# Macaron block: two gated feed-forwards around causal rotary attention with relative positions

A Trainium2 kernel in raw Bass, and a series of changes to it. Each change is traced through the code, then its result is given.

A Python model of the engines turns named steps into one list `order`; each engine's block walks that list and issues only its own steps, and counting semaphores order the data between engines. Feed-forward passes rotate through three `hidden` banks, with a tanh-based gate and operands split into high and low parts. Attention runs 44 tasks per sequence: TensorE writes negated scores into a `work` bank, VectorE adds a window of relative scores and mask and takes the minimum, and ScalarE exponentiates and sums into `denom`. Five of every eleven tasks are "lent": their exponentials go to `lent_p`, and GpSimd makes the low half of the probabilities. `recip_wide` multiplies 1/`denom` by `carried`, which undoes `SCALE` for the tasks that are not lent.

## The inputs

The reference program's inputs, by name, type and shape:

~~~text
L0_attn_x: float32 [8, 512, 128]
L0_attn_w_q: float32 [128, 128]
L0_attn_w_k: float32 [128, 128]
L0_attn_w_v: float32 [128, 128]
L0_attn_w_o: float32 [128, 128]
L0_attn_rel_emb: float32 [65, 8]
L0_ffn_Wg: float32 [8, 128, 512]
L0_ffn_Wu: float32 [8, 128, 512]
L0_ffn_Wd: float32 [8, 512, 128]
~~~

## The kernel

This version passes the check below. Parts that the changes do not touch are left out, as marked.

~~~python
import concourse.bass as bass
from concourse import mybir
from collections import defaultdict
from contextlib import ExitStack
import math
def macaron_kernel(nc, x_d, wg_d, wu_d, wd_d, watt_d, wo_d, rel_g_d, rel_g0_d, rel_c_d, rel_c0_d,
                   rel_k0_d, rel_v0_d, cos_d, sin_d, window_d, ident_d, lanes_d, rows_d, out_d):
    F32 = mybir.dt.float32
    F32R = mybir.dt.float32r
    F16 = mybir.dt.float16
    BF16 = mybir.dt.bfloat16
    ALU = mybir.AluOpType
    ACT = mybir.ActivationFunctionType
    AX = mybir.AxisListType
    P = 128
    B, L, D = x_d.shape
    E, _, F = wg_d.shape
    FC = F // P
    CH = E * FC
    NT = L // P
    H = 16
    DH = D // H
    R = 32
    HQ = 4
    HG = H // HQ
    W = P + R
    TILE = P * W
    NU = H * NT
    NQ = HG * NT
    QSCALE = -float(DH) ** -0.5
    EPS = 1e-5
    HI, LO = 0, 1
    HB = 3
    XB = 5
    WB = 3
    VB = 3
    TB = 6
    PB = 4
    SCALE = 2.0 ** 14
    VS = 3
    SPLITS = 5
    RELP = 9
    WQ, WQS, WK, WKS, WV = range(5)
    PASSES = (("A", 0), ("A", 1), ("A", 2), ("A", 3), ("B", 0), ("A", 4), ("B", 1), ("A", 5), ("B", 2),
              ("A", 6), ("B", 3), ("A", 7), ("B", 4), ("B", 5), ("B", 6), ("B", 7))
    NP = len(PASSES)
    PASS_OF = {what: p for p, what in enumerate(PASSES)}
    PART = 3 * CH
    UNITS_FROM, UNITS_TO = 146, 1406
    HEADS = (4, 2, 1, 1)
    TASKS = [(g, i, a) for g in range(HG) for i in range(NT) for a in range(0, HQ, HEADS[i])]
    NK = len(TASKS)
    GK = NK // HG
# ... lines 54 to 58 left out
    def first_of(quad):
        return quad // NT * GK + (0, 1, 3, 7)[quad % NT]
    def last_of(quad):
        return quad // NT * GK + (0, 2, 6, 10)[quad % NT]
    def task_of(quad, a):
        return first_of(quad) + a // HEADS[quad % NT]
    def lent(k):
        return k % GK in (2, 4, 6, 8, 10)
    def quad_of(k):
        return NT * (k // GK) + TASKS[k % NK][1]
    steps = {}
    LATE = 4.5
    LANDS = {"PE": 0.35, "ACT": 0.35, "DVE": 0.35, "POOL": 0.35, "SP": 2.6}
    def step(engine, takes, time, name, arg, *after, lands=None):
        before = ()
        if name in ("p_lo", "p_lent"):
            before = [(name, arg - 1), (name, arg - 2)]
        elif isinstance(arg, int):
            before = [(name, arg - 1)]
        elif isinstance(arg[0], int):
            before = [(name, (arg[0], arg[1] - 1) if arg[1] else (arg[0] - 1, PARTS[name] - 1))]
        steps[name, arg] = (engine, takes, LANDS[engine] if lands is None else lands, time,
                            [what for what in after if what[1] is not None], [what for what in before if what in steps])
    PARTS = {"split_hi": 3, "split_lo": 3, "project": 4, "rotate": 4, "qk_hi": 2, "qk_lo": 2, "qk_store": 2}
    def back(n, by):
        return n - by if n >= by else None
    def lower(k):
        return ("p_lent" if lent(k) else "p_lo"), k
    def done_with(k):
        return ("", None) if k is None else ("exp", k) if lent(k) else ("p_lo", k)
    def wide(columns):
        return 0.07 + columns / 960
    def act_wide(columns):
        return 0.05 + columns / 1200
# ... lines 93 to 123 left out
    def layer_norm(time, what, *after):
        into = PASS_OF["A", what[1]] + 2 if what[0] == "ln2" else PASS_OF["A" if what[0] == "ln1" else "B", what[1]]
        before = [("up", CH * (into - 1) - 1 if into >= 2 else None)]
        if what[0] != "ln2" and into >= 2 and PASSES[into - 2][0] == "A":
            before += [("project", (PASSES[into - 2][1], 3)), ("project_v", PASSES[into - 2][1])]
        step("DVE", 1.3, time, "ln_stats", what, *after, *before)
        step("POOL", 1.3, time, "ln_rstd", what, ("ln_stats", what))
        step("DVE", 0.1, time, "ln_shift", what, ("ln_rstd", what))
        step("ACT", 0.7, time, "ln_scaled", what, ("ln_shift", what))
        step("PE", 0.44, time, "ln_turned", what, ("ln_scaled", what))
        step("ACT", act_wide(L), time, "ln_hi", what, ("ln_turned", what))
        step("DVE", wide(L), time, "ln_lo", what, ("ln_hi", what))
    for p, (kind, t) in enumerate(PASSES):
# ... lines 137 to 140 left out
        if kind == "B":
            step("SP", 0.2, end, "store", t, ("sum", p))
            if t + XB < B:
                step("SP", 0.2, end, "load_x", t + XB, ("store", t))
            continue
        layer_norm(end, ("ln2", t), ("sum", p))
        for w in range(4):
            at = end + 12 + 8 * (w // 2)
            step("PE", 0.695, at, "project", (t, w), ("ln_lo", ("ln2", t)),
                 *([("project", (t, w - 1)), ("rotate", (t, w - 1))] if w else []),
                 *([("qk_store", (t, 0))] if w == 2 else []), *([("qk_store", (t - 1, 1))] if w == 0 and t else []))
            step("DVE", wide(L) + w % 2 * 1.05, at, "rotate", (t, w), ("project", (t, w)))
        step("PE", 0.9, end + 24, "project_v", t, ("ln_lo", ("ln2", t)))
        step("DVE", wide(L), end + 24, "v_add", t, ("project_v", t), ("v_split", SPLITS * t - 1 if t else None))
        for i in range(SPLITS):
            step("POOL", 1.25, end + 26 + 3 * i, "v_split", SPLITS * t + i, ("v_add", t),
                 ("values", NT * HG * (t - 1) - 1 if t >= 2 else None))
        for i in range(2):
            at = end + 15 + 8 * i
            step("ACT", act_wide(L), at, "qk_hi", (t, i), ("rotate", (t, 2 * i + 1)))
            step("POOL", 1.25, at, "qk_lo", (t, i), ("qk_hi", (t, i)))
            step("SP", 0.6, at, "qk_store", (t, i), ("qk_lo", (t, i)),
                 (("load_q", "load_k")[i], HG * (t + 1 - VB) - 1 if t >= VB else None), lands=4.5)
    for t in range(B):
        for g in range(HG):
            gg = HG * t + g
            first = due[GK * gg]
            step("SP", 0.3, first - 28, "load_q", gg, ("qk_store", (t, 0)), ("qrel", back(gg, 2)),
                 ("q_pad", NT * (gg - 1) - 1 if gg >= 2 else None), lands=LATE + 1)
            step("SP", 0.3, first - 14, "load_k", gg, ("qk_store", (t, 1)),
                 ("scores", GK * (gg - 1) - 1 if gg >= 2 else None), lands=LATE + 1)
            step("PE", 0.45, first - 22, "qrel", gg, ("load_q", gg))
            step("ACT", act_wide(L), first - 21, "qrel_copy", gg, ("qrel", gg), ("qrel_store", back(gg, 1)))
            step("SP", 0.5, first - 20, "qrel_store", gg, ("qrel_copy", gg),
                 ("load_window", NT * (gg - 1) - 1 if gg >= 2 else None), lands=LATE)
            for i in range(NT):
                quad = NT * gg + i
                begin = due[first_of(quad)]
                step("SP", 0.47, max(begin - 13, first - 13), "load_window", quad, ("qrel_store", gg),
                     ("prepare_lo", 5), ("near", last_of(quad - WB) if quad >= WB else None), lands=LATE)
                step("POOL", 1.0, begin - 6, "q_pad", quad, ("load_q", gg),
                     ("scores", last_of(quad - 2) if quad >= 2 else None))
                step("PE", 0.2 + 0.11 * (i + 1), due[last_of(quad)] + 8, "values", quad, ("values", back(quad, 1)),
                     ("p_turn", last_of(quad)), ("v_split", SPLITS * (t + 1) - 1), ("scale", gg - 1 if i == 0 and gg else None))
                step("SP", 0.5, due[last_of(quad)] + 5, "load_band", quad, ("store_band", last_of(quad)),
                     ("store_band", last_of(quad) - 1 if i else None), ("band_turn", back(gg, 1)),
                     ("load_band", back(quad, 1)), lands=LATE)
            at = due[last_of(NT * gg + NT - 1)] + 12
            step("SP", 1.8, at, "band_turn", gg, ("load_band", NT * gg + NT - 1), ("band_values", back(gg, 1)), lands=LATE)
            step("PE", 0.47, at, "band_values", gg, ("band_turn", gg), ("values", NT * gg))
            step("DVE", 0.1, at - 8, "recip", gg, ("exp", GK * (gg + 1) - 1), ("recip_wide", back(gg, 2)))
            step("POOL", 1.25, at - 7, "recip_wide", gg, ("recip", gg), ("outproj", back(gg, 1)))
            step("PE", 0.44, at - 4, "recip_turned", gg, ("recip_wide", gg))
            step("ACT", act_wide(L), at - 4, "recip_copy", gg, ("recip_turned", gg), ("outproj", back(gg, 1)))
            step("DVE", wide(L), at, "scale", gg, ("recip_copy", gg), ("band_values", gg), ("values", NT * gg + NT - 1))
            step("PE", 0.9, at, "outproj", gg, ("scale", gg))
            step("DVE", wide(L), at, "attention_sum", gg, ("outproj", gg))
        for k in range(NK * t, NK * (t + 1)):
            g, i, a = TASKS[k % NK]
            quad, columns = quad_of(k), HEADS[i] * (i + 1) * P
            step("PE", 0.01 * HEADS[i] + columns / 2350, due[k], "scores", k, ("q_pad", quad),
                 ("load_k", quad // NT), done_with(back(k, 2)))
            step("DVE", wide(HEADS[i] * (P if i == 0 else W)), due[k] + 0.5, "near", k, ("scores", k),
                 ("load_window", quad))
# ... lines 205 to 222 left out
    BANKS = 3
    TAKES = {"scores": ("bank", "done_with"), "qrel": ("bank", "qrel_copy"), "recip_turned": ("bank", "recip_copy"),
# ... lines 225 to 227 left out
    GIVES = defaultdict(list)
# ... lines 229 to 240 left out
    def opened(key):
        engine, _, _, time, after, _ = steps[key]
        ready[key] = max([0.0] + [given[what] for what in after])
        open_steps[engine].append((time, key))
# ... lines 245 to 278 left out
    LN = {arg: m + 1 for m, arg in enumerate(arg for name, arg in order if name == "ln_stats")}
# ... lines 280 to 285 left out
    zwin_h = nc.dram_tensor("rel_window_scratch", [2 * NQ * TILE], F32, kind="Internal")
    pwin_h = nc.dram_tensor("prob_window_scratch", [2 * NQ * 2 * TILE], F16, kind="Internal")
    q_h = nc.dram_tensor("q_scratch", [VB * 4 * P * L], F32, kind="Internal")
    k_h = nc.dram_tensor("k_scratch", [VB * 4 * P * L], F32, kind="Internal")
    zwin_t, pwin_t, q_t, k_t = (h.ap().tensor for h in (zwin_h, pwin_h, q_h, k_h))
    ctx = ExitStack()
    with ctx:
        def sb(name, shape, dt=F32):
            return ctx.enter_context(nc.sbuf_tensor(name, shape, dt))
        def pb(name, shape):
            return ctx.enter_context(nc.psum_tensor(name, shape, F32))
        def sem(name):
            return ctx.enter_context(nc.semaphore(name))
# ... lines 299 to 430 left out
        def task(k):
            g, i, a = TASKS[k % NK]
            return NT * (k // GK) + i, i, range(a, a + HEADS[i]), (i + 1) * P
        def unit(quad, a):
            return HQ * quad + a
        def turned(k):
            return s_pt[k % TB], 16 * (k // TB + 1)
# ... lines 438 to 441 left out
        def stored(k):
            return s_pst[k % PB], stores[k]
        lows, lents = [], []
        for k in range(B * NK):
            lents.append((lents[-1] if lents else 0) + int(lent(k)))
            lows.append(k + 1 - lents[-1])
        def lower_part(k):
            return (s_plent, lents[k]) if lent(k) else (s_plo, lows[k])
        def exp_of(k):
            return lent_p if lent(k) else work[bank_of["scores", k]]
        def turned_probs(k):
            return probs_t[:, k % TB, :].bitcast(F16).rearrange("p (b q) -> p b q", q=P)
        def parts(v):
            return v.rearrange("p j a g d -> p (j a g) d")
        def rotated(t, w):
            return 6 * t + (1, 2, 4, 5)[w]
        def feeds(name, t):
            p = PASS_OF["A", t] + 2 if name == "ln2" else PASS_OF["A" if name == "ln1" else "B", t]
            return p, p % 2
        def wait(eng, semaphore, value):
            if value > 0:
                eng.wait_ge(semaphore, value)
        block = ctx.enter_context(nc.Block())
        @block.sync
        def _(sp):
            def load_expert(e):
                dst = stage[e % 2]
                sp.dma_start(dst[:, 0:F], wg_d[e]).then_inc(s_wgate[e % 2], 16)
                sp.dma_start(dst[:, F:2 * F], wu_d[e]).then_inc(s_wup[e % 2], 16)
                sp.dma_start(dst[:, 2 * F:3 * F].rearrange("p (c d) -> p c d", c=FC),
                             wd_d[e].rearrange("(c p) d -> p c d", p=P)).then_inc(s_wdown[e % 2], 16)
            def load_x(t):
                sp.dma_start(x_s[t % XB][:, :].rearrange("p (t d) -> p t d", t=NT), x_v[t]).then_inc(s_x[t % XB], 16)
            load_x(0)
            sp.dma_start(ident[:, :], ident_d).then_inc(s_ident, 16)
            for e in range(2):
                load_expert(e)
            constants = ((window, window_d), (raw_att, watt_d), (wo[:, :, :].rearrange("p g d -> p (g d)"), wo_d),
                         (cos_s[:, :], cos_d), (sin_s[:, :], sin_d), (rel_k0[:, :], rel_k0_d),
                         (rel_v0[:, :], rel_v0_d),
                         (lanes[:, :], lanes_d), (raw_rel[:, 0:P], rel_g_d), (raw_rel[:, P:2 * P], rel_g0_d),
                         (raw_rel[:, 2 * P:3 * P], rel_c_d), (raw_rel[:, 3 * P:4 * P], rel_c0_d),
                         (rows[:, :], rows_d))
            for name, arg in order:
                if name == "constants":
                    for dst, src in constants[7 * arg:7 * arg + 7]:
                        sp.dma_start(dst, src).then_inc(s_const, 16)
                if name == "fill":
                    sp.wait_ge(s_const, 16 * 13)
                    sp.wait_ge(s_half, 1)
                    if arg < 4:
                        quads = 2 * NT // 4
                        sp.dma_start(bass.AP(zwin_t, arg * quads * HQ * TILE,
                                             [[HQ * W, P], [HQ * TILE, quads], [1, HQ * W]]),
                                     window[:, None, :].to_broadcast([P, quads, HQ * W])).then_inc(s_fill, 16)
                    else:
                        sp.dma_start(bass.AP(pwin_t, (arg - 4) * NQ * 2 * TILE, [[W, P], [TILE, 2 * HQ], [1, R]]),
                                     bands[:, 0, :, :, :].rearrange("p h a r -> p (h a) r")).then_inc(s_fill, 16)
                if name == "load_expert":
                    sp.wait_ge(s_wsplit_hi, 3 * (arg - 1))
                    sp.wait_ge(s_wsplit_lo, 2 * (arg - 1))
                    sp.wait_ge(s_wsplit_dlo, arg - 1)
                    load_expert(arg)
                if name == "qk_store":
                    t, i = arg
                    sp.wait_ge(s_qkhi, 2 * t + i + 1)
                    sp.wait_ge(s_qklo, 2 * t + i + 1)
# ... lines 509 to 511 left out
                    for copy in range(2):
                        sp.dma_start(bass.AP((q_t, k_t)[i], base + copy * (1 + i) * P * L,
                                             [[L, P], [(2 - i) * P * L, 2], [1, L]]),
                                     rope[:, :, :]).then_inc(s_qst[i], 16)
                if name in ("load_q", "load_k"):
                    i = int(name == "load_k")
                    t, g = arg // HG, arg % HG
                    sp.wait_ge(s_qst[i], 32 * (t + 1))
                    if arg >= 2 and i == 0:
                        sp.wait_ge(s_g, arg - 1)
                        sp.wait_ge(s_qp, NT * (arg - 1))
                    if arg >= 2 and i == 1:
                        sp.wait_ge(s_sc, GK * (arg - 1))
                    dst, loaded = ((qq, s_qld), (kk, s_kld))[i]
                    sp.dma_start(dst[:, arg % 2, :].bitcast(F32),
                                 bass.AP((q_t, k_t)[i], t % VB * 4 * P * L + g * L,
                                         [[HG * L, HQ], [H * L, 4 * DH], [1, L]])).then_inc(loaded[arg % 2], 16)
                if name == "qrel_store":
                    if arg == 0:
                        sp.wait_ge(s_fill, 16 * 6)
                    sp.wait_ge(s_gev, arg + 1)
                    if arg >= 2:
                        for quad in range(NT * (arg - 1) - WB, NT * (arg - 1)):
                            sp.wait_ge(s_win[quad % WB], 16 * (quad // WB + 1))
                    sp.dma_start(bass.AP(zwin_t, arg % 2 * NT * HQ * TILE + HQ,
                                         [[HQ * (W + 1), P], [HQ * TILE, NT], [1, R * HQ]]), g_s[:, :, :]
                                 ).then_inc(s_gst, 16)
                if name == "load_window":
                    gg, i = arg // NT, arg % NT
                    sp.wait_ge(s_gst, 16 * (gg + 1))
                    if arg >= WB:
                        sp.wait_ge(s_near, last_of(arg - WB) + 1)
                    elif arg < 2:
                        sp.wait_ge(s_att_lo, 1)
                        sp.wait_ge(s_relp, RELP)
                    sp.dma_start(rel_win[:, arg % WB, :, :].rearrange("p c a -> p (c a)"),
                                 bass.AP(zwin_t, (gg % 2 * NT + i) * HQ * TILE, [[HQ * W, P], [1, HQ * W]])
                                 ).then_inc(s_win[arg % WB], 16)
                if name == "store_band":
                    quad, i, places, keys = task(arg)
                    n = len(places)
                    sp.wait_ge(*lower_part(arg))
                    if arg == 0:
                        sp.wait_ge(s_fill, 16 * 6)
                    if quad >= 2 * NT:
                        sp.wait_ge(s_bl[i], 16 * (quad // NT - 1))
                    heads = probs[:, arg % PB, 0:2 * n * keys].rearrange("p (h n k) -> p h n k", h=2, n=n)
                    lo = R if i == 0 else 0
                    near = heads[:, :, :, keys - W + lo:keys]
                    base = (quad % (2 * NT) * 2 * HQ + places[0]) * TILE + lo
                    if n == 2:
                        for part in (HI, LO):
                            sp.dma_start(bass.AP(pwin_t, base + part * HQ * TILE, [[W, P], [TILE, n], [1, W - lo]]),
                                         near[:, part, :, :]).then_inc(stored(arg)[0], 16)
                    else:
                        sp.dma_start(bass.AP(pwin_t, base, [[W, P], [HQ * TILE // n, 2 * n], [1, W - lo]]),
                                     near.rearrange("p h n k -> p (h n) k")).then_inc(stored(arg)[0], 16)
                if name == "p_turn":
                    quad, i, places, keys = task(arg)
                    blocks = 2 * len(places) * (i + 1)
                    sp.wait_ge(*lower_part(arg))
                    if arg >= TB:
                        sp.wait_ge(s_pv, quad_of(arg - TB) + 1)
# ... lines 575 to 579 left out
                if name == "load_band":
# ... lines 581 to 584 left out
                    sp.dma_start(bands[:, i, :, :, :].rearrange("p h a r -> p (h a) r"),
                                 bass.AP(pwin_t, arg % (2 * NT) * 2 * HQ * TILE + 1,
                                         [[W + 1, P], [TILE, 2 * HQ], [1, R]])).then_inc(s_bl[i], 16)
                if name == "band_turn":
                    for i in range(NT):
# ... lines 590 to 604 left out
        def _(pe):
            def three(out, w_hi, w_lo, m_hi, m_lo, start=True, stop=True):
                pe.matmul(out, w_hi, m_hi, start=start, stop=False)
                pe.matmul(out, w_hi, m_lo, start=False, stop=False)
                return pe.matmul(out, w_lo, m_hi, start=False, stop=stop)
            def transposes(dst, src):
                for i in range(NT):
                    done = pe.transpose(dst[:, i * P:(i + 1) * P], src[:, i * P:(i + 1) * P], ident[:, :])
                return done
            def take_bank(name, arg):
                held = held_before[name, arg]
                if held is not None:
                    was, x = held
                    if was == "scores" and lent(x):
                        quad, i, places, _ = task(x)
                        pe.wait_ge(s_exp, unit(quad, places[-1]) + 1)
                    elif was == "scores":
                        pe.wait_ge(*lower_part(x))
                    if was == "qrel":
                        pe.wait_ge(s_gev, x + 1)
                    if was == "recip_turned":
                        pe.wait_ge(s_rcc, x + 1)
                    if was == "outproj":
                        pe.wait_ge(s_x2, x + 1)
                    if was == "sum_turned":
                        pe.wait_ge(s_sum, x + 1)
                    if was == "ln_turned":
                        pe.wait_ge(s_xlo, LN[x] + 1)
                    if was == "project":
                        pe.wait_ge(s_rope, rotated(*x))
                    if was == "project_v":
                        pe.wait_ge(s_v, x + 1)
                return work[bank_of[name, arg]]
# ... lines 638 to 644 left out
            for name, arg in order:
# ... lines 646 to 649 left out
                if name == "gate":
# ... lines 651 to 653 left out
                    if k == 0:
                        kind, t = PASSES[p]
                        pe.wait_ge(s_xhi, LN["ln1" if kind == "A" else "ln3", t] + 1)
                        pe.wait_ge(s_xlo, LN["ln1" if kind == "A" else "ln3", t] + 1)
                    wait(pe, s_hid, arg - 1)
                    three(hidden[2 * arg % 3][:, :], wg[:, HI, e, cols], wg[:, LO, e, cols],
                          x_hi, x_lo).then_inc(s_gate, 1)
                if name == "up":
                    if p == 0 and k % FC == 0:
                        pe.wait_ge(s_wsplit_hi, 3 * e + 2)
                        pe.wait_ge(s_wsplit_lo, 2 * e + 2)
                    wait(pe, s_act, arg)
                    three(hidden[(2 * arg + 1) % 3][:, :], wu[:, HI, e, cols], wu[:, LO, e, cols],
                          x_hi, x_lo).then_inc(s_up, 1)
# ... lines 668 to 728 left out
                if name == "values":
# ... lines 730 to 733 left out
                    if arg == 0:
                        pe.wait_ge(s_half, 1)
                    if i == 0:
                        pe.wait_ge(s_vs, SPLITS * (t + 1))
# ... lines 738 to 767 left out
        def _(act):
            def split_expert(e, piece):
                loaded = (s_wgate, s_wup, s_wdown)[piece][e % 2]
                act.wait_ge(loaded, 16 * (e // 2 + 1))
                act.copy((wg, wu, wd)[piece][:, HI, e, :],
                         stage[e % 2][:, piece * F:(piece + 1) * F]).then_inc(s_wsplit_hi, 1)
            def norm_scaled(m, x, sums):
                act.wait_ge(s_shift, m + 1)
                wait(act, s_xnt, m)
                wait(act, s_ftok, sums)
                for i in range(NT):
                    done = act.activation(xn[:, i * P:(i + 1) * P], x[:, i * P:(i + 1) * P], ACT.Identity,
                                          scale=rstd[:, i:i + 1], bias=shift[:, i:i + 1])
                done.then_inc(s_xn, 1)
# ... lines 782 to 787 left out
            for name, arg in order:
                if name == "tanh":
                    act.wait_ge(s_gate, arg + 1)
                    wait(act, s_hlo, arg + 1 - HB)
                    act.activation(hid[:, arg % HB, :], hidden[2 * arg % 3][:, :], ACT.Tanh,
                                   scale=0.5).then_inc(s_tanh, 1)
                if name == "hi":
                    act.wait_ge(s_hid, arg + 1)
                    wait(act, s_down, arg - 1)
                    act.copy(hid_hi[:, arg % 2, :], hid[:, arg % HB, :]).then_inc(s_hhi, 1)
# ... lines 798 to 820 left out
                if name == "qrel_copy":
                    act.wait_ge(s_g, arg + 1)
                    wait(act, s_gst, 16 * arg)
                    act.copy(g_s[:, :, :].rearrange("p h r -> p (h r)"),
                             work[bank_of["qrel", arg]][:, :]).then_inc(s_gev, 1)
                if name == "exp":
                    quad, i, places, keys = task(arg)
                    gg = quad // NT
                    act.wait_ge(s_max, arg + 1)
                    if arg % GK == 0:
                        wait(act, s_rc, gg - 1)
                    scores = work[bank_of["scores", arg]]
                    if lent(arg):
                        wait(act, s_plent, lents[arg] - 1)
                        act.wait_ge(s_shifted, lents[arg])
                    for n, a in enumerate(places):
                        place = unit(quad, a) % NU
                        bias = shifted[:, place:place + 1] if lent(arg) else negmax[:, place:place + 1]
                        act.activation(exp_of(arg)[:, n * keys:(n + 1) * keys], scores[:, n * keys:(n + 1) * keys], ACT.Exp,
                                       scale=-1.0, bias=bias,
                                       accum_out=denom[:, gg % 2, i, a:a + 1]).then_inc(s_exp, 1)
                if name == "p_hi":
                    quad, i, places, keys = task(arg)
                    cols = len(places) * keys
                    act.wait_ge(s_exp, unit(quad, places[-1]) + 1)
                    if arg >= PB:
                        act.wait_ge(*turned(arg - PB))
                        act.wait_ge(*stored(arg - PB))
                    if lent(arg):
                        act.copy(probs[:, arg % PB, 0:cols], lent_p[:, 0:cols]).then_inc(s_phi, 1)
                    else:
                        act.mul(probs[:, arg % PB, 0:cols], work[bank_of["scores", arg]][:, 0:cols],
                                SCALE).then_inc(s_phi, 1)
                if name == "recip_copy":
                    act.wait_ge(s_rdt, arg + 1)
                    act.copy(ctx_s[:, :], work[bank_of["recip_turned", arg]][:, :]).then_inc(s_rcc, 1)
        @block.vector
        def _(dve):
            def split_down(e):
                dve.wait_ge(s_wsplit_hi, 3 * e + 3)
                dve.tensor_tensor(wd[:, LO, e, :], stage[e % 2][:, 2 * F:3 * F],
                                  wd[:, HI, e, :].bitcast(F32), ALU.subtract).then_inc(s_wsplit_dlo, 1)
            def norm_stats(m, x):
                for i in range(NT):
                    done = dve.bn_stats(stats[:, i, :], x[:, i * P:(i + 1) * P])
                done.then_inc(s_st, 1)
                dve.wait_ge(s_st, m + 1)
                dve.memset(settled[:, :], 0.0)
                for i in range(NT):
                    done = dve.bn_aggr(moments[:, i, :], stats[:, i, :])
                done.then_inc(s_mom, 1)
            def norm_shift(m):
                dve.wait_ge(s_rstd, m + 1)
                dve.scalar_tensor_tensor(out=shift[:, :], in0=moments[:, :, 0], scalar=-1.0, in1=rstd[:, :],
                                         op0=ALU.mult, op1=ALU.mult).then_inc(s_shift, 1)
            def norm_lo(m, dst, bank):
                dve.wait_ge(s_xhi, m + 1)
                dve.tensor_tensor(dst[:, LO, :], bank[:, :], dst[:, HI, :].bitcast(F32),
                                  ALU.subtract).then_inc(s_xlo, 1)
            dve.memset(ctx_p[:, :], 0.0)
            dve.memset(minus_half[:, :], -0.5)
            dve.memset(bands[:, 0, :, :, :].rearrange("p h a r -> p (h a r)"), 0.0)
            dve.memset(eps[:, :], EPS).then_inc(s_half, 1)
            dve.memset(carried[:, :, :], 1.0 / SCALE).then_inc(s_carried, 1)
            dve.wait_ge(s_carried, 1)
            for k in range(GK):
                g, i, a = TASKS[k]
                if lent(k):
                    done = dve.memset(carried[:, i, a:a + HEADS[i]], 1.0)
            done.then_inc(s_carried, 1)
            dve.wait_ge(s_x[0], 16)
            norm_stats(0, x_s[0])
            norm_shift(0)
            norm_lo(0, xt[0], hidden[2])
            split_down(0)
            for name, arg in order:
                if name == "gated":
                    dve.wait_ge(s_tanh, arg + 1)
                    dve.scalar_tensor_tensor(out=hid[:, arg % HB, :], in0=hid[:, arg % HB, :], scalar=1.0,
                                             in1=hidden[2 * arg % 3][:, :], op0=ALU.add,
                                             op1=ALU.mult).then_inc(s_act, 1)
                if name == "product":
                    dve.wait_ge(s_act, arg + 1)
                    dve.wait_ge(s_up, arg + 1)
                    dve.tensor_tensor(hid[:, arg % HB, :], hid[:, arg % HB, :], hidden[(2 * arg + 1) % 3][:, :],
                                      ALU.mult).then_inc(s_hid, 1)
                if name == "split_lo" and arg[1] == 2:
                    split_down(arg[0])
# ... lines 909 to 977 left out
                if name == "v_add":
                    dve.wait_ge(s_projv, arg + 1)
                    wait(dve, s_vs, SPLITS * arg)
                    dve.tensor_tensor(v_s[:, :, :].rearrange("p (j h) d -> p j (h d)", j=NT),
                                      work[bank_of["project_v", arg]][:, :].rearrange("p (a b) -> p a b", a=NT),
                                      rel_v0[:, None, :].to_broadcast([P, NT, P]), ALU.add).then_inc(s_v, 1)
                if name in ("near", "largest"):
                    quad, i, places, keys = task(arg)
                    heads = work[bank_of["scores", arg]][:, 0:len(places) * keys].rearrange(
                        "p (n k) -> p n k", k=keys)
                if name == "near":
# ... lines 989 to 991 left out
                    if places[0] == 0:
                        dve.wait_ge(s_win[quad % WB], 16 * (quad // WB + 1))
                    dve.tensor_tensor(near, near, rel_win[:, quad % WB, lo:W, places[0]:places[-1] + 1].rearrange(
                        "p c a -> p a c"), ALU.add).then_inc(s_near, 1)
                if name == "largest":
                    place = unit(quad, places[0]) % NU
                    dve.wait_ge(s_near, arg + 1)
                    dve.tensor_reduce(negmax[:, place:place + len(places)], heads, AX.X, ALU.min).then_inc(s_max, 1)
                    if lent(arg):
                        dve.wait_ge(s_max, arg + 1)
                        dve.tensor_scalar(shifted[:, place:place + len(places)], negmax[:, place:place + len(places)],
                                          math.log(SCALE), None, ALU.add).then_inc(s_shifted, 1)
                if name == "p_lo":
                    quad, i, places, keys = task(arg)
# ... lines 1006 to 1011 left out
                if name == "recip":
                    dve.wait_ge(s_exp, NQ * (arg + 1))
                    wait(dve, s_rw, arg - 1)
                    dve.reciprocal(rdenom[:, arg % 2, :, :], denom[:, arg % 2, :, :]).then_inc(s_rc, 1)
# ... lines 1016 to 1026 left out
        def _(pool):
            def split_expert(e, piece):
                w = (wg, wu)[piece]
                pool.wait_ge(s_wsplit_hi, 3 * e + piece + 1)
                pool.tensor_tensor(w[:, LO, e, :], stage[e % 2][:, piece * F:(piece + 1) * F],
                                   w[:, HI, e, :].bitcast(F32), ALU.subtract).then_inc(s_wsplit_lo, 1)
            def norm(m):
                pool.wait_ge(s_mom, m + 1)
                pool.tensor_tensor(var_eps[:, :], moments[:, :, 1], eps[:, :], ALU.add).then_inc(s_ve, 1)
                pool.wait_ge(s_ve, m + 1)
                pool.tensor_tensor(rstd[:, :], var_eps[:, :], minus_half[:, :], ALU.pow).then_inc(s_rstd, 1)
            pool.wait_ge(s_half, 1)
            norm(0)
            for piece in range(2):
                split_expert(0, piece)
            for name, arg in order:
                if name == "lo":
                    pool.wait_ge(s_hhi, arg + 1)
                    pool.tensor_tensor(hid_lo[:, arg % 2, :], hid[:, arg % HB, :],
                                       hid_hi[:, arg % 2, :].bitcast(F32), ALU.subtract).then_inc(s_hlo, 1)
                if name == "split_lo" and arg[1] < 2:
                    split_expert(*arg)
                if name == "ln_rstd":
                    norm(LN[arg])
                if name == "qk_lo":
                    t, i = arg
                    pool.wait_ge(s_qkhi, 2 * t + i + 1)
                    pool.tensor_tensor(rope[:, LO, :], rope[:, LO, :], rope[:, HI, :],
                                       ALU.subtract).then_inc(s_qklo, 1)
                if name == "p_lent":
                    quad, i, places, keys = task(arg)
                    cols = len(places) * keys
                    pool.wait_ge(s_phi, arg + 1)
                    pool.tensor_tensor(probs[:, arg % PB, cols:2 * cols], lent_p[:, 0:cols],
                                       probs[:, arg % PB, 0:cols], ALU.subtract).then_inc(s_plent, 1)
                if name == "recip_wide":
                    if arg == 0:
                        pool.wait_ge(s_carried, 2)
                    pool.wait_ge(s_rc, arg + 1)
                    wait(pool, s_o, arg)
                    pool.tensor_tensor(ctx_s[:, :].rearrange("p (n r) -> p n r", r=R),
                                       rdenom[:, arg % 2, :, :].rearrange("p i a -> p (i a)")[:, :, None].to_broadcast(
                                           [P, NQ, R]),
                                       carried[:, :, :].rearrange("p i a -> p (i a)")[:, :, None].to_broadcast(
                                           [P, NQ, R]), ALU.mult).then_inc(s_rw, 1)
                if name == "v_split":
                    t, i = arg // SPLITS, arg % SPLITS
                    part = parts(values[:, t % 2, :, :, :, i // 2, :])
                    pool.wait_ge(s_v, t + 1)
                    wait(pool, s_vs, arg)
                    if t >= 2:
                        pool.wait_ge(s_pv, NT * HG * (t - 1))
                    if i % 2 == 0:
                        pool.tensor_copy(part, v_s[:, :, :]).then_inc(s_vs, 1)
                    else:
                        pool.tensor_tensor(v_s[:, :, :], v_s[:, :, :], part, ALU.subtract).then_inc(s_vs, 1)
                if name == "q_pad":
                    gg, i = arg // NT, arg % NT
                    if i == 0:
                        pool.wait_ge(s_qld[gg % 2], 16 * (gg // 2 + 1))
                    if arg >= 2:
                        pool.wait_ge(s_sc, last_of(arg - 2) + 1)
                    shape = [P, HQ, P]
                    pool.tensor_tensor(q_pad[:, arg % 2, :, :],
                                       qq[:, gg % 2, i * P:(i + 1) * P].bitcast(F32)[:, None, :].to_broadcast(shape),
                                       rows[:, :, None].to_broadcast(shape), ALU.mult).then_inc(s_qp, 1)
_OUT = ((8, 512, 128), "float32")
def kernel(**inputs):
# ... lines 1095 to 1100 left out
    P, L, H, DH, R, HQ = 128, x.shape[1], 16, 8, 32, 4
    f32 = np.float32
    def dh_major(w):
        return np.asarray(w).reshape(H, DH, P).transpose(1, 0, 2)
    def swapped(w):
        return dh_major(w).reshape(DH // 2, 2, H, P)[:, ::-1].reshape(DH, H, P)
# ... lines 1107 to 1123 left out
    sin = np.repeat(np.sin(angle.astype(np.float64)), 2, axis=0) * np.tile([-1.0, 1.0], DH // 2)[:, None]
    i, w = np.arange(P)[:, None], np.arange(P + R)[None, :]
    window = np.repeat(np.where(w > i + R, 1e30, 0.0), HQ, axis=1)
    lanes = np.tile(np.repeat([[0.0, 1.0], [1.0, -1.0], [0.0, 1.0], [1.0, -1.0]], DH, axis=0), (HQ, 1))
    rows = np.repeat(np.eye(HQ), R, axis=0)
    arrays = {
# ... lines 1130 to 1133 left out
        "rel_k0": np.repeat(rel[0], H)[:, None], "rel_v0": np.tile(rel[0], (P, H)),
# ... lines 1135 to 1140 left out
    for name, a in arrays.items():
        a = np.ascontiguousarray(a)
        given[f"in_{name}"] = a
        args.append(nc.dram_tensor(f"in_{name}", a.shape, mybir.dt.from_np(a.dtype), kind="ExternalInput").ap())
    args.append(nc.dram_tensor("out", _OUT[0], mybir.dt.float32, kind="ExternalOutput").ap())
# ... lines 1146 to 1148 left out
~~~

## The check

Each version is built for the chip and then run in the instruction-level simulator with its race detector on. The run must end, and the outputs must be finite and agree with the reference within bounds. A version can fail by a data race (a PSUM bank conflict among them), a semaphore race, a deadlock, NaN or inf, wrong values, a read of memory that it has not written, or a refusal by the build. The simulator fills memory that was never written with NaN and refuses most reads of bytes that still belong to an earlier tile.

## Change 1, to the kernel above

~~~diff
--- before.py
+++ after.py
@@ -1060,8 +1060,6 @@
                     pool.tensor_tensor(probs[:, arg % PB, cols:2 * cols], lent_p[:, 0:cols],
                                        probs[:, arg % PB, 0:cols], ALU.subtract).then_inc(s_plent, 1)
                 if name == "recip_wide":
-                    if arg == 0:
-                        pool.wait_ge(s_carried, 2)
                     pool.wait_ge(s_rc, arg + 1)
                     wait(pool, s_o, arg)
                     pool.tensor_tensor(ctx_s[:, :].rearrange("p (n r) -> p n r", r=R),
~~~

The change removes the GpSimd engine's wait for `s_carried` to reach 2 before the first `recip_wide`, leaving the waits on `s_rc` and `s_o`. Two things are to be checked: whether `s_rc`, raised by the `reciprocal` on VectorE, also shows that every memset of `carried` has landed, and whether no read of `carried` comes ahead of that first wait on `s_rc`.

VectorE fills `carried` ahead of its step loop: one memset of `1.0 / SCALE`, then five of 1.0 for the lent k = 2, 4, 6, 8 and 10. Behind them on the same queue stands `norm_stats(0, x_s[0])`, with four `bn_stats`, `done.then_inc(s_st, 1)` and `dve.wait_ge(s_st, m + 1)`. The `reciprocal` that raises `s_rc` comes later still, after a wait for `s_exp` to reach 16.

The Trainium skill's PSUM page calls the VectorE queue strict FIFO and says that an increment attached to an engine instruction fires on completion. Its VectorE page reports that one intervening VectorE op removes the stale read seen between neighbours. The `reciprocal` that carries the increment stands behind all six memsets on the VectorE queue, so `s_rc` at 1 shows all six memsets landed.

The printed reader of `carried` is the `tensor_tensor` in `recip_wide`. Above it stands `pool.wait_ge(s_rc, arg + 1)`, which asks for 1 at arg 0, while `wait(pool, s_o, arg)` skips a value of 0. VectorE's own `dve.wait_ge(s_carried, 1)` is still met by the full memset.

Verdict: it passes the check.

Result: the version passed the check.

## Change 2, on top of change 1

~~~diff
--- before.py
+++ after.py
@@ -881,8 +881,8 @@
             dve.memset(minus_half[:, :], -0.5)
             dve.memset(bands[:, 0, :, :, :].rearrange("p h a r -> p (h a r)"), 0.0)
             dve.memset(eps[:, :], EPS).then_inc(s_half, 1)
-            dve.memset(carried[:, :, :], 1.0 / SCALE).then_inc(s_carried, 1)
-            dve.wait_ge(s_carried, 1)
+            dve.memset(carried[:, :, :], 1.0 / SCALE)
+            dve.wait_ge(s_half, 1)
             for k in range(GK):
                 g, i, a = TASKS[k]
                 if lent(k):
~~~

The change removes the `s_carried` increment from the full memset of `carried` and makes VectorE wait on `s_half` instead before it writes 1.0 into the lent places. Two things are to be checked: whether no remaining wait needs `s_carried` to count both increments, and whether the wait on `s_half` orders the full memset of `carried` before the memsets that overwrite parts of it.

In the version it starts from, `recip_wide` waits on `s_rc` and `s_o` only, and the one printed wait on `s_carried` is `dve.wait_ge(s_carried, 1)`, which this diff removes. The semaphore now ends at 1, raised by `done.then_inc(s_carried, 1)`, and no printed wait counts it. Nothing hangs on it.

`s_half` is raised by `dve.memset(eps[:, :], EPS).then_inc(s_half, 1)`, VectorE's fourth memset after `ctx_p`, `minus_half` and `bands`. The full memset of `carried` is the fifth and now carries no increment. `dve.wait_ge(s_half, 1)` is therefore met once the fourth completes, while the fifth can still be in flight. The first lent k is 2, where `TASKS[2]` has i = 1 and a = 2, so the next memset writes `carried[:, 1, 2:4]`, bytes that the fifth also writes.

Queue order does not close the gap: the Trainium skill's VectorE page calls the drain between ops a start-to-start gap and not a data-visibility fence. Two writes to `carried` stand with no completion between them, which the race detector refuses.

Verdict: it fails with a data race.

Result: the version failed with a data race.

~~~text
RaceCondition: Single-core race (core 0)
WRITE(carried) without proper synchronization with prior op WRITE(carried) which is DVE instruction #5, but this WRITE is only synchronized with DVE instructions through #4.
Prior Instruction I-22135 : DVE Memset out=[dt.float32@carried_set:[[16, 128], [1, 16]]] mode=Const constant=947912704 
Current Instruction I-22137 : DVE Memset wait:S[exponent_set]>=1 out=[dt.float32@carried_set+6:[[16, 128], [1, 2]]] mode=Const constant=1065353216 
~~~

## Change 3, to the kernel above

~~~diff
--- before.py
+++ after.py
@@ -490,10 +490,9 @@
                     sp.wait_ge(s_const, 16 * 13)
                     sp.wait_ge(s_half, 1)
                     if arg < 4:
-                        quads = 2 * NT // 4
-                        sp.dma_start(bass.AP(zwin_t, arg * quads * HQ * TILE,
-                                             [[HQ * W, P], [HQ * TILE, quads], [1, HQ * W]]),
-                                     window[:, None, :].to_broadcast([P, quads, HQ * W])).then_inc(s_fill, 16)
+                        sp.dma_start(bass.AP(zwin_t, arg // 2 * NQ * TILE + arg % 2 * NT // 2 * HQ * W,
+                                             [[NQ * W, P], [HQ * W, NT // 2], [1, HQ * W]]),
+                                     window[:, None, :].to_broadcast([P, NT // 2, HQ * W])).then_inc(s_fill, 16)
                     else:
                         sp.dma_start(bass.AP(pwin_t, (arg - 4) * NQ * 2 * TILE, [[W, P], [TILE, 2 * HQ], [1, R]]),
                                      bands[:, 0, :, :, :].rearrange("p h a r -> p (h a) r")).then_inc(s_fill, 16)
@@ -533,9 +532,8 @@
                     if arg >= 2:
                         for quad in range(NT * (arg - 1) - WB, NT * (arg - 1)):
                             sp.wait_ge(s_win[quad % WB], 16 * (quad // WB + 1))
-                    sp.dma_start(bass.AP(zwin_t, arg % 2 * NT * HQ * TILE + HQ,
-                                         [[HQ * (W + 1), P], [HQ * TILE, NT], [1, R * HQ]]), g_s[:, :, :]
-                                 ).then_inc(s_gst, 16)
+                    sp.dma_start(bass.AP(zwin_t, arg % 2 * NQ * TILE + 1, [[NQ * W + 1, P], [W, NQ], [1, R]]),
+                                 g_s[:, :, :].rearrange("p i (a r) -> p (i a) r", r=R)).then_inc(s_gst, 16)
                 if name == "load_window":
                     gg, i = arg // NT, arg % NT
                     sp.wait_ge(s_gst, 16 * (gg + 1))
@@ -544,8 +542,8 @@
                     elif arg < 2:
                         sp.wait_ge(s_att_lo, 1)
                         sp.wait_ge(s_relp, RELP)
-                    sp.dma_start(rel_win[:, arg % WB, :, :].rearrange("p c a -> p (c a)"),
-                                 bass.AP(zwin_t, (gg % 2 * NT + i) * HQ * TILE, [[HQ * W, P], [1, HQ * W]])
+                    sp.dma_start(rel_win[:, arg % WB, :, :].rearrange("p a c -> p (a c)"),
+                                 bass.AP(zwin_t, gg % 2 * NQ * TILE + i * HQ * W, [[NQ * W, P], [1, HQ * W]])
                                  ).then_inc(s_win[arg % WB], 16)
                 if name == "store_band":
                     quad, i, places, keys = task(arg)
@@ -615,6 +613,12 @@
                 held = held_before[name, arg]
                 if held is not None:
                     was, x = held
+                    if was == "gate":
+                        pe.wait_ge(s_act, x + 1)
+                    if was == "up":
+                        pe.wait_ge(s_hid, x + 1)
+                    if was == "scores" and not lent(x):
+                        pe.wait_ge(*lower_part(x))
                     if was == "scores" and lent(x):
                         quad, i, places, _ = task(x)
                         pe.wait_ge(s_exp, unit(quad, places[-1]) + 1)
~~~

The change lays `zwin_t` out by partition row, then tile and head, rewrites the fill, `qrel_store` and `load_window` accesses to match, and adds waits to `take_bank`. Two things are to be checked: whether `window`, `g_s`, `zwin_t` and `rel_win` hold heads and columns in the order in which `near` reads them, and whether each added wait that runs is met by work not queued behind it.

`near` slices `rel_win[:, quad % WB, lo:W, places[0]:places[-1] + 1]`, so columns are the outer axis and heads the inner: column c, head a lies at flat 4c + a. `window` comes from `np.repeat(..., HQ, axis=1)`, the same order. In `load_window`, `"p a c -> p (a c)"` only renames the axes and copies 640 numbers flat, so the mask itself still lands where `near` expects it.

The removed `qrel_store` put element j of a tile's `g_s` row at flat 4(p + 1) + j: column p + 1 + j // 4, head j % 4. `g_s` is filled as before, but the new store reads j as 32a + r and writes flat 160a + 1 + p + r. In row 0, j = 96 belongs to column 25, head 0, and goes to flat 481, read as column 120, head 1. Column 120 exceeds 0 + 32, so the fill's 1e30 there is overwritten by a finite score.

In `take_bank`, `gate` and `up` write `hidden`, not `work`, and the third wait repeats the existing `elif`; no circle forms. Relative scores reach wrong columns, later keys lose their mask, and the output is wrong.

Verdict: it gives wrong values.

Result: the version gave wrong values.

~~~text
output 0 (8, 512, 128): relative error 3.499e-01 (under 2e-2 is asked for); farthest at (4, 1, 83): -10.121353149414062 for 6.851409435272217
~~~
